# A change to a kernel

A Trainium2 kernel in Tile for eight cores. Each change is traced through the code before it is run; then its result is given, and at the end why.

## The inputs

From the reference program:

~~~python
kernel_name = 'mk_adaln_d1_jaxref_r8_0e0a1a'
~~~

The reference program's inputs, by name, type and shape, before any split over the cores:

~~~text
L0_attn_hidden_states: bfloat16 [32, 256, 128]
L0_attn_w_q: bfloat16 [32, 128]
L0_attn_w_k: bfloat16 [32, 128]
L0_attn_w_v: bfloat16 [32, 128]
L0_attn_w_o: bfloat16 [128, 32]
L0_attn_gate: bfloat16 [1]
L0_attn_memory: bfloat16 [32, 32]
L0_attn_memory_norm: bfloat16 [32]
L0_ffn_w_gate: bfloat16 [8, 128]
L0_ffn_W1: bfloat16 [8, 128, 512]
L0_ffn_b1: bfloat16 [8, 512]
L0_ffn_W2: bfloat16 [8, 512, 128]
L0_ffn_b2: bfloat16 [8, 128]
L0_c: bfloat16 [32, 128]
L0_wmod: bfloat16 [128, 768]
~~~

## The kernel

This version passes the check below. Lines that stand in the diff are not repeated here, as marked.

~~~python
# ... lines 1 to 4 stand in the diff
from concourse.replica_groups import get_dma_mask_from_physical, logical_to_physical_core_id
F32 = mybir.dt.float32
BF = mybir.dt.bfloat16
ALU = mybir.AluOpType
ACTF = mybir.ActivationFunctionType
AX = mybir.AxisListType
POOL = mybir.EngineType.Pool
SP = mybir.EngineType.SP
P = 128
LN_EPS = 1e-5
EPS = 1e-6
E = 8
def input_shard_spec():
    ax = ("core_a", "core_b", "hbm")
    return {"L0_attn_hidden_states": (ax, None, None), "L0_c": (ax, None)}
def route_to_root(arm):
    rank = arm.logical % 8
    base = arm.logical - rank
    phys = [logical_to_physical_core_id(base + r, arm.node_id_4) for r in range(8)]
    masks = [get_dma_mask_from_physical(p, phys[0]) for p in phys]
    root = PhysicalAddress.from_phys(phys[0], node_id=arm.node_id_4)
    return rank, root, masks[rank], sum(bin(m).count("1") for m in masks)
def kernel(tc, ins, outs):
    nc = tc.nc
    out = outs[0]
    x_d = ins["L0_attn_hidden_states"]
    with (
        tc.sbuf_pool(name="const", bufs=1) as cp,
        tc.sbuf_pool(name="work", bufs=2) as wp,
        tc.sbuf_pool(name="gel", bufs=8) as gp,
# ... lines 35 to 40 stand in the diff
            if not wide:
                return pf.tile(shape, dtype, name=name, tag="f")
# ... lines 43 to 50 stand in the diff
        wmod = cp.tile([P, 768], BF, name="wmod")
        c_sb = cp.tile([4, P], BF, name="c_sb")
        ident = cp.tile([P, P], BF, name="ident")
        mask = cp.tile([P, 2, 64], BF, name="mask")
        mem32 = cp.tile([32, 33], BF, name="mem32")
        wo4 = cp.tile([P, 4, 32], BF, name="wo4")
        gate_bc = cp.tile([P, 1], BF, name="gate_bc")
        wg_sb = cp.tile([E, P], BF, name="wg_sb")
        b1_sb = cp.tile([E, 512], BF, name="b1_sb")
        b2_sb = cp.tile([E, P], BF, name="b2_sb")
        w1 = cp.tile([P, E, 512], BF, name="w1")
        w2 = cp.tile([P, E, 4, P], BF, name="w2")
        for b in range(2):
            nc.sync.dma_start(out=x_sb[0][:, b], in_=xv[:, b])
# ... lines 65 to 70 stand in the diff
        nc.sync.dma_start(out=x_sb[1][:], in_=xv[:, 2:4])
        nc.sync.dma_start(out=wo4[:], in_=ins["L0_attn_w_o"][:, :].unsqueeze(1).to_broadcast([P, 4, 32]))
        nc.sync.dma_start(out=wg_sb[:], in_=ins["L0_ffn_w_gate"][:, :])
        nc.sync.dma_start(out=b1_sb[:], in_=ins["L0_ffn_b1"][:, :])
        nc.sync.dma_start(out=b2_sb[:], in_=ins["L0_ffn_b2"][:, :])
        for lo, hi in ((0, 1), (1, 2), (2, 4), (4, 8)):
            nc.sync.dma_start(out=w1[:, lo:hi], in_=ins["L0_ffn_W1"][lo:hi].rearrange("e d h -> d e h"))
            nc.sync.dma_start(out=w2[:, lo:hi], in_=ins["L0_ffn_W2"][lo:hi].rearrange("e (p c) d -> p e c d", c=4))
        nc.vector.memset(ident[:], 1.0)
        nc.gpsimd.affine_select(out=ident[:], in_=ident[:], compare_op=ALU.is_equal, fill=0.0, base=0,
# ... lines 81 to 87 stand in the diff
        bmask = cp.tile([P, 4, P], BF, name="bmask")
        nc.vector.memset(bmask[:], 0.0)
        for g in range(4):
            nc.vector.memset(bmask[32 * g:32 * g + 32, g, :], 1.0)
        ones32 = cp.tile([32, 32], BF, name="ones32")
        nc.vector.memset(ones32[:], 1.0)
        am = [cp.tile([P, 2, 4, 2, 64], BF, name=f"am{ph}") for ph in range(2)]
        v1 = [cp.tile([P, 2, 2, 33], BF, name=f"v1{ph}") for ph in range(2)]
        for ph in range(2):
            nc.vector.memset(v1[ph][:, :, :, 32:33], 1.0)
        wog = cp.tile([P, 4, 2, P], BF, name="wog")
        nc.vector.memset(wog[:], 0.0)
        def stats(mv, src, lo, hi):
            st = wp.tile([P, 4, 6], F32, name="st")
            for g in range(lo, hi):
                nc.vector.bn_stats(out=st[:, g], in_=src(g))
            for g in range(lo, hi):
                nc.vector.bn_aggr(out=mv[:, g], in_=st[:, g])
        def rsqrt(rs, mv, lo, hi):
            ve = wp.tile([P, 4], F32, name="ve")
            nc.vector.tensor_scalar_add(ve[:, lo:hi], mv[:, lo:hi, 1], LN_EPS)
            nc.gpsimd.tensor_tensor(out=rs[:, lo:hi], in0=ve[:, lo:hi], in1=mhalf[:, lo:hi], op=ALU.pow)
        def moments(name):
            return cp.tile([P, 4, 2], F32, name="mv" + name), cp.tile([P, 4], F32, name="rs" + name)
        def x_tile(ph):
            return lambda g: x_sb[ph][:, g // 2, (g % 2) * P:(g % 2 + 1) * P]
        def normalize(eng, dst, src, mv, rs, g):
            eng.tensor_scalar(out=dst[:, g], in0=src(g), scalar1=mv[:, g, 0:1], scalar2=rs[:, g:g + 1],
                              op0=ALU.subtract, op1=ALU.mult)
        def transposes(n, bb, name, wide):
            t_ps = ps([P, 2, P], BF, name, wide)
            for j in range(2):
                nc.tensor.transpose(t_ps[:, j], n[:, 2 * bb + j], ident[:])
            return t_ps
        def modulate(h, t_ps, ph, i, bb, act):
            b = 2 * ph + bb
            dst, src = h[:, bb], t_ps[:]
            if i == 0:
                dst = dst.rearrange("d a q -> d (a q)").rearrange("d (h j q) -> d j h q", h=2, j=2)
                src = src.rearrange("d j (h q) -> d j h q", h=2)
            if act:
                nc.scalar.activation(out=dst, in_=src, func=ACTF.Identity, scale=modT[:, i + 1, b:b + 1], bias=modT[:, i, b:b + 1])
            else:
                nc.vector.tensor_scalar(out=dst, in0=src, scalar1=modT[:, i + 1, b:b + 1], scalar2=modT[:, i, b:b + 1],
                                        op0=ALU.mult, op1=ALU.add)
        def scores(pr, wide):
            qs, qB, ks = pr
            a = []
            for hk, hq in ((0, 0), (0, 1), (1, 1)):
                t = ps([P, 4, 64], F32, "a", wide)
# ... lines 138 to 152 stand in the diff
            for g in range(4):
                for hh in range(2):
                    nc.tensor.matmul(mn[:, 1, g], lhsT=am[ph][:, hh, g], rhs=v1[ph][:, hh, g // 2], start=hh == 0, stop=hh == 1)
            return mn
        def combine(mn):
            dn = wp.tile([P, 2, 4], F32, name="dn")
            nc.vector.tensor_scalar_max(dn[:], mn[:, :, :, 32], EPS)
            rd = wp.tile([P, 2, 4], F32, name="rd")
            nc.vector.reciprocal(rd[:], dn[:])
            cmb = wp.tile([P, 4, 2, 32], BF, name="cmb")
            nc.vector.tensor_tensor(out=cmb[:].rearrange("p g t e -> p t g e"), in0=mn[:, :, :, 0:32],
                                    in1=rd[:].unsqueeze(3).to_broadcast([P, 2, 4, 32]), op=ALU.mult)
            return cmb
        def residual_start(ph, wide):
            x2 = []
            for bb in range(2):
                x2_ps = ps([P, 2, P], F32, "x2", wide)
# ... lines 170 to 187 stand in the diff
            for g in range(4):
# ... lines 189 to 223 stand in the diff
            kp = ps([P, 2, P], F32, "kp")
            for bb in range(2):
                for g in (2 * bb, 2 * bb + 1):
                    nc.tensor.matmul(qp[32 * g:32 * g + 32], lhsT=wT[:, 0:32], rhs=h[:, g // 2, :, g % 2],
                                     start=True, stop=True, tile_position=(0, 32 * g))
                nc.tensor.matmul(kp[64 * bb:64 * bb + 64], lhsT=wT[:, 32:96], rhs=h[:, bb],
                                 start=True, stop=True, tile_position=(0, 64 * bb))
            vp = ps([P, 2, 2, 32], F32, "vp")
            for bb in range(2):
                for hh in range(2):
                    nc.tensor.matmul(vp[:, hh, bb], lhsT=h[:, bb, hh].rearrange("d j q -> d (j q)"), rhs=wT[:, 96:128],
                                     start=True, stop=True)
            yield
            qe = wp.tile([P, P], F32, name="qe")
            nc.vector.tensor_scalar_min(qe[:], qp[:], 0.0)
            ke = wp.tile([P, 2, P], F32, name="ke")
            nc.scalar.activation(out=ke[:], in_=kp[:], func=ACTF.Relu, scale=-1.0)
            nc.scalar.activation(out=qe[:], in_=qe[:], func=ACTF.Exp)
            nc.scalar.activation(out=ke[:], in_=ke[:], func=ACTF.Exp, scale=-1.0)
            yield
            qs = cp.tile([P, P], BF, name=f"qs{ph}")
            nc.vector.scalar_tensor_tensor(out=qs[:], in0=qp[:], scalar=0.0, in1=qe[:], op0=ALU.max, op1=ALU.add)
            qB = cp.tile([P, 4, P], BF, name=f"qB{ph}")
            qeng = nc.gpsimd if ph else nc.vector
            qeng.tensor_tensor(out=qB[:], in0=qs[:].unsqueeze(1).to_broadcast([P, 4, P]), in1=bmask[:], op=ALU.mult)
            ks = cp.tile([P, 2, P], BF, name=f"ks{ph}")
            for hh in range(2):
                nc.vector.scalar_tensor_tensor(out=ks[:, hh], in0=kp[:, hh], scalar=0.0, in1=ke[:, hh], op0=ALU.max, op1=ALU.add)
            yield
            nc.vector.tensor_scalar_mul(v1[ph][:, :, :, 0:32], vp[:], gl[:])
            yield qs, qB, ks
        x2f = lambda x2: (lambda g: x2[g // 2][:, g % 2])
        cT_ps = ps([P, 4], F32, "cT_ps")
        nc.tensor.matmul(cT_ps[:], lhsT=c_sb[:], rhs=ident[0:4, 0:4], start=True, stop=True)
        ns_ps = ps([32, 1], F32, "ns_ps")
        nc.tensor.matmul(ns_ps[:], lhsT=ones32[:], rhs=mem32[:, 32:33], start=True, stop=True)
        mvA, rsA = moments("A")
        stats(mvA, x_tile(0), 0, 2)
        rsqrt(rsA, mvA, 0, 2)
        hc = cp.tile([P, 4], F32, name="hc")
# ... lines 264 to 271 stand in the diff
        nc.vector.scalar_tensor_tensor(out=silT[:], in0=th_c[:], scalar=1.0, in1=hc[:], op0=ALU.add, op1=ALU.mult)
        modT_ps = ps([P, 5, 4], F32, "modT_ps")
        for i, j in enumerate((0, 1, 3, 4, 2)):
            nc.tensor.matmul(modT_ps[:, i], lhsT=wmod[:, j * P:(j + 1) * P], rhs=silT[:], start=True, stop=True)
        n1A = wp.tile([P, 4, P], BF, name="n1")
        for g in range(2):
            normalize(nc.vector, n1A, x_tile(0), mvA, rsA, g)
        tA0 = transposes(n1A, 0, "hT_ps", True)
        wT_ps = ps([P, 96], BF, "wT_ps")
        nc.tensor.transpose(wT_ps[:], wst[:], ident[0:96, 0:96])
        modT = cp.tile([P, 4, 4], F32, name="modT")
        nc.vector.tensor_copy(out=modT[:, 0::2], in_=modT_ps[:, 0:4:2])
# ... lines 284 to 433 stand in the diff
                              pid=root.pnc, routing_id=root.rid, dma_engine_mask=mask_)
                if rank == 0:
# ... lines 436 to 470 stand in the diff
            for k in range(n):
                gelu(k)
                if k >= 1:
# ... lines 474 to 480 stand in the diff
~~~

## The check

Each version is built for the chip and then run in the instruction-level simulator with its race detector on. The run must end, and the outputs must be finite and agree with the reference within bounds. A version can fail by a data race, a semaphore race, a deadlock, NaN or inf, wrong values, a read of memory that it has not written, or a refusal by the build. The simulator fills memory that was never written with NaN and refuses most reads of bytes that still belong to an earlier tile. Tile gives a tile its slot at its first write; tiles of one tag take their slots in the order in which the code first writes them, while other ready work may be reordered; a deadlock over slots is found when the kernel is built. The race detector takes semaphore waits and drains, with what follows from them, as order. Queue order serves between TensorE's matmuls and transposes, except in the row-tile case below; on another engine it does not order a compute instruction's write after an earlier compute instruction's read, whatever the distance. It also counts as data races, when nothing orders them, two engines on one PSUM bank and 32-partition quadrant, reads included; two matmuls from different row tiles of one tiling mode into one bank and quadrant; and two Pool instructions in which different Q7 cores both read or both write the same 16 partitions, the cores being counted from each operand's start partition. A wait on an engine's compute instruction covers its earlier compute instructions. Most reads of SBUF or PSUM bytes last written under another tensor's name are refused, padding included.

## Change 1, to the kernel above

~~~diff
--- before.py
+++ after.py
@@ -1,4 +1,3 @@
-from contextlib import ExitStack
 from concourse import bass, mybir
 from concourse.libnrt import PhysicalAddress
 from concourse.masks import make_identity
@@ -35,6 +34,7 @@
         tc.psum_pool(name="pl1", bufs=3) as pl1,
         tc.psum_pool(name="py", bufs=2) as py,
         tc.psum_pool(name="pf", bufs=3) as pf,
+        tc.manual_schedule(),
     ):
         turn = [0]
         def ps(shape, dtype, name, wide=True):
@@ -43,8 +43,6 @@
             pool, tag = [(pf, "f"), (pl1, "hp"), (py, "yp"), (pf, "f"), (pl1, "hp"), (py, "yp"), (pf, "f"), (pl1, "hp")][turn[0] % 8]
             turn[0] += 1
             return pool.tile(shape, dtype, name=name, tag=tag)
-        front = ExitStack()
-        front.enter_context(tc.manual_schedule())
         xv = x_d[:, :, :].rearrange("b (p j) d -> p b (j d)", j=2)
         x_sb = [cp.tile([P, 2, 256], BF, name=f"x_sb{ph}") for ph in range(2)]
         wst = cp.tile([96, P], BF, name="wst")
@@ -65,6 +63,7 @@
         nc.scalar.dma_start(out=c_sb[:], in_=ins["L0_c"][:, :])
         nc.scalar.dma_start(out=wmod[:], in_=ins["L0_wmod"][:, :])
         nc.scalar.preload_act_table(ACTF.Exp)
+        nc.scalar.dma_start(out=gate_bc[:], in_=ins["L0_attn_gate"][:].unsqueeze(0).to_broadcast([P, 1]))
         nc.sync.dma_start(out=wst[0:32], in_=ins["L0_attn_w_q"][:, :])
         nc.sync.dma_start(out=wst[32:64], in_=ins["L0_attn_w_k"][:, :])
         nc.sync.dma_start(out=wst[64:96], in_=ins["L0_attn_w_v"][:, :])
@@ -81,7 +80,6 @@
                                 pattern=[[-1, P]], channel_multiplier=1)
         nc.gpsimd.dma_start(out=mem32[:, 32:33], in_=ins["L0_attn_memory_norm"][:].unsqueeze(1))
         nc.gpsimd.dma_start(out=mem32[:, 0:32], in_=ins["L0_attn_memory"][:, :])
-        nc.gpsimd.dma_start(out=gate_bc[:], in_=ins["L0_attn_gate"][:].unsqueeze(0).to_broadcast([P, 1]))
         nc.vector.memset(mask[:], 1.0)
         mhalf = cp.tile([P, 4], F32, name="mhalf")
         nc.vector.memset(mhalf[:], -0.5)
@@ -138,15 +136,15 @@
                 nc.tensor.matmul(t[:], lhsT=ks[:, hk], rhs=qB[:, :, 64 * hq:64 * hq + 64], start=True, stop=True)
                 a.append(t)
             return a
-        def masked(ph, a, act):
+        def masked(ph, a, eng):
             mb = mask[:].unsqueeze(1).to_broadcast([P, 2, 2, 64])
             for k, (hk, hq) in enumerate(((0, 0), (1, 1))):
                 nc.vector.tensor_tensor(out=am[ph][:, hk, :, hq].rearrange("p (b j) q -> p b j q", b=2),
                                         in0=a[2 * k][:].rearrange("p (b j) q -> p b j q", b=2), in1=mb, op=ALU.mult)
-            if act:
+            if eng is nc.scalar:
                 nc.scalar.copy(out=am[ph][:, 0, :, 1], in_=a[1][:])
             else:
-                nc.vector.tensor_copy(out=am[ph][:, 0, :, 1], in_=a[1][:])
+                eng.tensor_copy(out=am[ph][:, 0, :, 1], in_=a[1][:])
         def readout(ph, pr, wide):
             mn = ps([P, 2, 4, 33], F32, "mn", wide)
             nc.tensor.matmul(mn[:, 0], lhsT=pr[0][:], rhs=memB[:], start=True, stop=True)
@@ -170,18 +168,24 @@
                 nc.tensor.matmul(x2_ps[:], lhsT=ident[:], rhs=x_sb[ph][:, bb], start=True, stop=False)
                 x2.append(x2_ps)
             return x2
-        def residual(ph, cmb, x2, wide):
-            ct = wp.tile([P, 2, P], BF, name="ct")
+        def residual_T(cmb, wide):
             ct_ps = ps([P, 2, P], BF, "ct_ps", wide)
             for bb in range(2):
                 nc.tensor.transpose(ct_ps[:, bb], cmb[:, 2 * bb:2 * bb + 2].rearrange("p j t e -> p (j t e)"), ident[:])
+            return ct_ps
+        def residual_copy(ct_ps):
+            ct = wp.tile([P, 2, P], BF, name="ct")
             nc.vector.tensor_copy(out=ct[:], in_=ct_ps[:])
+            return ct
+        def residual(ph, ct, x2):
             for bb in range(2):
                 nc.tensor.matmul(x2[bb][:], lhsT=ct[:, bb], rhs=wog[:, 2 * ph + bb], start=False, stop=True)
-        def router(h2, wide):
+        def logits(h2, wide):
             lg_ps = ps([P, 4, E], F32, "lg_ps", wide)
             for g in range(4):
-                nc.tensor.matmul(lg_ps[:, g], lhsT=h2[:, g // 2, g % 2], rhs=wgT[:], start=True, stop=True)
+                nc.tensor.matmul(lg_ps[:, g], lhsT=h2[:, g // 2, g % 2], rhs=st["wgT"][:], start=True, stop=True)
+            return lg_ps
+        def router(lg_ps):
             lg = wp.tile([P, 4, E], F32, name="lg")
             nc.vector.tensor_copy(out=lg[:], in_=lg_ps[:])
             t8 = wp.tile([P, 4, 8], F32, name="t8")
@@ -189,35 +193,45 @@
                 nc.vector.max(out=t8[:, g], in_=lg[:, g])
             dl = wp.tile([P, 4, E], F32, name="dl")
             nc.vector.tensor_tensor(out=dl[:], in0=lg[:], in1=t8[:, :, 0:1].to_broadcast([P, 4, E]), op=ALU.subtract)
-            er = wp.tile([P, 4, E], F32, name="er")
+            cw = wp.tile([P, 4, E], F32, name="cw")
+            nc.vector.tensor_tensor(out=cw[:], in0=lg[:], in1=t8[:, :, 1:2].to_broadcast([P, 4, E]), op=ALU.is_ge)
+            yield
             th = wp.tile([P, 4, E], F32, name="th")
             nc.scalar.activation(out=th[:], in_=dl[:], func=ACTF.Tanh, scale=0.5)
+            yield
             nc.vector.tensor_scalar(out=th[:], in0=th[:], scalar1=-0.5, scalar2=0.5, op0=ALU.mult, op1=ALU.add)
+            er = wp.tile([P, 4, E], F32, name="er")
             nc.vector.reciprocal(er[:], th[:])
             nc.vector.tensor_scalar_add(er[:], er[:], -1.0)
-            cw = wp.tile([P, 4, E], F32, name="cw")
-            nc.vector.tensor_tensor(out=cw[:], in0=lg[:], in1=t8[:, :, 1:2].to_broadcast([P, 4, E]), op=ALU.is_ge)
+            yield
             se = wp.tile([P, 4], F32, name="se")
             nc.vector.reduce_sum(out=se[:], in_=er[:], axis=AX.X)
+            nc.vector.tensor_tensor(out=cw[:], in0=cw[:], in1=er[:], op=ALU.mult)
             ri = wp.tile([P, 4], F32, name="ri")
             nc.vector.reciprocal(ri[:], se[:])
-            nc.vector.tensor_tensor(out=cw[:], in0=cw[:], in1=er[:], op=ALU.mult)
             nc.vector.tensor_tensor(out=cw[:], in0=cw[:], in1=ri[:].unsqueeze(2).to_broadcast([P, 4, E]), op=ALU.mult)
-            return cw
-        def bias_start(cw):
             cwb = wp.tile([P, 4, E], BF, name="cwb")
-            nc.vector.tensor_copy(out=cwb[:], in_=cw[:])
+            nc.gpsimd.tensor_copy(out=cwb[:], in_=cw[:])
+            yield cw, cwb
+        def bias_T(cwb):
             cwT_ps = ps([E, 4, P], BF, "cwT_ps", False)
             for g in range(4):
                 nc.tensor.transpose(cwT_ps[:, g], cwb[:, g], ident[:])
+            return cwT_ps
+        def bias_copy(cwT_ps):
             cwT = wp.tile([E, 4, P], BF, name="cwT")
             nc.vector.tensor_copy(out=cwT[:], in_=cwT_ps[:])
+            return cwT
+        def bias_mm(cwT):
             bb_ps = ps([P, 4, P], F32, "bb_ps", False)
             for g in range(4):
                 nc.tensor.matmul(bb_ps[:, g], lhsT=cwT[:, g], rhs=b2_sb[:], start=True, stop=True)
-            acc = wp.tile([P, 4, P], F32, name="acc")
-            nc.vector.tensor_copy(out=acc[:], in_=bb_ps[:])
-            return acc
+            return bb_ps
+        def bias_fold(bb_ps, ph, x2s):
+            t = wp.tile([P, 2, 2, P], F32, name="gbb")
+            gv = gb[:, 2 * ph:2 * ph + 2].unsqueeze(2).to_broadcast([P, 2, 2, P])
+            nc.vector.tensor_tensor(out=t[:], in0=bb_ps[:].rearrange("p (b j) d -> p b j d", b=2), in1=gv, op=ALU.mult)
+            nc.gpsimd.tensor_tensor(out=x2s[:], in0=x2s[:], in1=t[:], op=ALU.add)
         def project(ph, hs):
             h = hs[:].rearrange("d b a q -> d b (a q)").rearrange("d b (h j q) -> d b h j q", h=2, j=2)
             qp = ps([P, P], F32, "qp")
@@ -264,8 +278,6 @@
         nc.vector.tensor_scalar_mul(hc[:], cT_ps[:], 0.5)
         th_c = cp.tile([P, 4], F32, name="th_c")
         nc.scalar.activation(out=th_c[:], in_=hc[:], func=ACTF.Tanh)
-        tg = cp.tile([P, 1], F32, name="tg")
-        nc.scalar.activation(out=tg[:], in_=gate_bc[:], func=ACTF.Tanh, scale=0.5)
         stats(mvA, x_tile(0), 2, 4)
         rsqrt(rsA, mvA, 2, 4)
         silT = cp.tile([P, 4], BF, name="silT")
@@ -284,150 +296,217 @@
         nc.vector.tensor_scalar_add(modT[:, 1::2], modT_ps[:, 1:4:2], 1.0)
         hA = wp.tile([P, 2, 2, P], BF, name="hT")
         modulate(hA, tA0, 0, 0, 0, True)
+        wT = cp.tile([P, P], BF, name="wT")
+        nc.vector.tensor_copy(out=wT[:, 0:64], in_=wT_ps[:, 0:64])
         for g in range(2, 4):
             normalize(nc.vector, n1A, x_tile(0), mvA, rsA, g)
         tA1 = transposes(n1A, 1, "hT_ps", True)
-        sg = cp.tile([P, 1], F32, name="sg")
-        nc.vector.tensor_scalar(out=sg[:], in0=tg[:], scalar1=0.5, scalar2=0.5, op0=ALU.mult, op1=ALU.add)
-        wT = cp.tile([P, P], BF, name="wT")
-        nc.vector.tensor_copy(out=wT[:, 0:64], in_=wT_ps[:, 0:64])
         nc.vector.tensor_copy(out=wT[:, 64:128], in_=wT_ps[:, 32:96])
         modulate(hA, tA1, 0, 0, 1, False)
+        tg = cp.tile([P, 1], F32, name="tg")
+        nc.scalar.activation(out=tg[:], in_=gate_bc[:], func=ACTF.Tanh, scale=0.5)
         gaa = cp.tile([P, 4], F32, name="gaa")
         nc.scalar.activation(out=gaa[:], in_=modT_ps[:, 4], func=ACTF.Abs, scale=2.0)
+        gas = cp.tile([P, 4], F32, name="gas")
+        nc.vector.tensor_scalar(out=gas[:], in0=modT_ps[:, 4], scalar1=0.0, scalar2=-0.5, op0=ALU.is_ge, op1=ALU.add)
+        rep32 = cp.tile([32, 4, 32], BF, name="rep32")
+        nc.gpsimd.tensor_copy(out=rep32[:], in_=ident[0:32, 0:32].unsqueeze(1).to_broadcast([32, 4, 32]))
+        gl = cp.tile([P, 1], F32, name="gl")
+        nc.gpsimd.tensor_scalar(out=gl[:], in0=tg[:], scalar1=-0.5, scalar2=0.5, op0=ALU.mult, op1=ALU.add)
+        sg = cp.tile([P, 1], F32, name="sg")
+        nc.gpsimd.tensor_scalar(out=sg[:], in0=tg[:], scalar1=0.5, scalar2=0.5, op0=ALU.mult, op1=ALU.add)
+        gaT = cp.tile([P, 4], F32, name="gaT")
+        nc.vector.scalar_tensor_tensor(out=gaT[:], in0=gaa[:], scalar=0.5, in1=gas[:], op0=ALU.max, op1=ALU.mult)
+        gm = cp.tile([32, 1], F32, name="gm")
+        nc.vector.scalar_tensor_tensor(out=gm[:], in0=ns_ps[:], scalar=EPS, in1=sg[0:32], op0=ALU.is_ge, op1=ALU.mult)
+        nc.gpsimd.tensor_scalar_mul(mem32[:, 0:32], mem32[:, 0:32], gm[:])
         nc.gpsimd.affine_select(out=mask[:], in_=mask[:], compare_op=ALU.is_ge, fill=0.0, base=63,
                                 pattern=[[1, 2], [1, 64]], channel_multiplier=-1)
         nc.gpsimd.affine_select(out=mask[0:64], in_=mask[0:64], compare_op=ALU.is_ge, fill=0.0, base=0,
                                 pattern=[[0, 2], [1, 64]], channel_multiplier=-1)
-        for ph in range(2):
-            nc.gpsimd.memset(am[ph][:, 1, :, 0], 0.0)
         pA = project(0, hA)
         next(pA)
-        gl = cp.tile([P, 1], F32, name="gl")
-        nc.vector.tensor_scalar(out=gl[:], in0=tg[:], scalar1=-0.5, scalar2=0.5, op0=ALU.mult, op1=ALU.add)
-        gm = cp.tile([32, 1], F32, name="gm")
-        nc.vector.scalar_tensor_tensor(out=gm[:], in0=ns_ps[:], scalar=EPS, in1=sg[0:32], op0=ALU.is_ge, op1=ALU.mult)
-        gas = cp.tile([P, 4], F32, name="gas")
-        nc.vector.tensor_scalar(out=gas[:], in0=modT_ps[:, 4], scalar1=0.0, scalar2=-0.5, op0=ALU.is_ge, op1=ALU.add)
-        nc.vector.tensor_scalar_mul(mem32[:, 0:32], mem32[:, 0:32], gm[:])
-        gaT = cp.tile([P, 4], F32, name="gaT")
-        nc.vector.scalar_tensor_tensor(out=gaT[:], in0=gaa[:], scalar=0.5, in1=gas[:], op0=ALU.max, op1=ALU.mult)
-        rep32 = cp.tile([32, 4, 32], BF, name="rep32")
-        nc.vector.tensor_copy(out=rep32[:], in_=ident[0:32, 0:32].unsqueeze(1).to_broadcast([32, 4, 32]))
         woG = cp.tile([P, 4, P], BF, name="woG")
-        def scale_wo(b):
-            nc.scalar.activation(out=woG[:, b], in_=wo4[:].rearrange("p r e -> p (r e)"), func=ACTF.Identity, scale=gaT[:, b:b + 1])
+        mvB, rsB = moments("B")
+        stB = wp.tile([P, 4, 6], F32, name="st")
+        nc.vector.bn_stats(out=stB[:, 0], in_=x_tile(1)(0))
         next(pA)
-        mvB, rsB = moments("B")
-        stats(mvB, x_tile(1), 0, 4)
-        rsqrt(rsB, mvB, 0, 4)
+        for g in range(1, 4):
+            nc.vector.bn_stats(out=stB[:, g], in_=x_tile(1)(g))
+        mem_ps = ps([P, 33], F32, "mem_ps")
+        nc.tensor.matmul(mem_ps[:], lhsT=rep32[:].rearrange("p r k -> p (r k)"), rhs=mem32[:], start=True, stop=True)
+        memB = cp.tile([P, 4, 33], BF, name="memB")
+        nc.vector.tensor_tensor(out=memB[:], in0=mem_ps[:].unsqueeze(1).to_broadcast([P, 4, 33]),
+                                in1=bmask[:, :, 0:33], op=ALU.mult)
+        nc.gpsimd.memset(am[0][:, 1, :, 0], 0.0)
         next(pA)
         projA = next(pA)
         for b in range(4):
-            scale_wo(b)
-        mem_ps = ps([P, 33], F32, "mem_ps")
-        nc.tensor.matmul(mem_ps[:], lhsT=rep32[:].rearrange("p r k -> p (r k)"), rhs=mem32[:], start=True, stop=True)
+            nc.scalar.activation(out=woG[:, b], in_=wo4[:].rearrange("p r e -> p (r e)"), func=ACTF.Identity, scale=gaT[:, b:b + 1])
         aA = scores(projA, True)
-        memB = cp.tile([P, 4, 33], BF, name="memB")
-        nc.vector.tensor_tensor(out=memB[:], in0=mem_ps[:].unsqueeze(1).to_broadcast([P, 4, 33]),
-                                in1=bmask[:, :, 0:33], op=ALU.mult)
-        masked(0, aA, True)
+        masked(0, aA, nc.scalar)
         wog_ps = ps([P, 4, P], BF, "wog_ps")
+        mnA = readout(0, projA, True)
         for b in range(4):
             nc.tensor.transpose(wog_ps[:, b], woG[:, b], ident[:])
-        mnA = readout(0, projA, True)
         x2A = residual_start(0, True)
         nc.scalar.copy(out=wog[64:128, :, 1], in_=wog_ps[64:128])
         nc.scalar.copy(out=wog[0:64, :, 0], in_=wog_ps[0:64])
+        for g in range(4):
+            nc.vector.bn_aggr(out=mvB[:, g], in_=stB[:, g])
+        rsqrt(rsB, mvB, 0, 4)
         n1B = wp.tile([P, 4, P], BF, name="n1")
-        for g in range(2):
+        cmbA = combine(mnA)
+        nc.gpsimd.memset(am[1][:, 1, :, 0], 0.0)
+        hB = wp.tile([P, 2, 2, P], BF, name="hT")
+        ct_ps = residual_T(cmbA, True)
+        normalize(nc.vector, n1B, x_tile(1), mvB, rsB, 0)
+        ctA = residual_copy(ct_ps)
+        residual(0, ctA, x2A)
+        normalize(nc.vector, n1B, x_tile(1), mvB, rsB, 1)
+        tB = transposes(n1B, 0, "hT_ps", True)
+        modulate(hB, tB, 1, 0, 0, True)
+        mv2A, rs2A = moments("2A")
+        stats(mv2A, x2f(x2A), 0, 2)
+        rsqrt(rs2A, mv2A, 0, 2)
+        for g in range(2, 4):
             normalize(nc.vector, n1B, x_tile(1), mvB, rsB, g)
-        cmbA = combine(mnA)
-        normalize(nc.vector, n1B, x_tile(1), mvB, rsB, 2)
-        residual(0, cmbA, x2A, True)
-        normalize(nc.vector, n1B, x_tile(1), mvB, rsB, 3)
-        hB = wp.tile([P, 2, 2, P], BF, name="hT")
-        for bb in range(2):
-            modulate(hB, transposes(n1B, bb, "hT_ps", True), 1, 0, bb, True)
-        mv2A, rs2A = moments("2A")
-        for lo in (0, 2):
-            stats(mv2A, x2f(x2A), lo, lo + 2)
-            rsqrt(rs2A, mv2A, lo, lo + 2)
+        tB = transposes(n1B, 1, "hT_ps", True)
+        modulate(hB, tB, 1, 0, 1, True)
+        stats(mv2A, x2f(x2A), 2, 4)
+        rsqrt(rs2A, mv2A, 2, 4)
         pB = project(1, hB)
         next(pB)
-        next(pB)
-        g4_ps = ps([4, P], F32, "g4_ps")
-        nc.tensor.matmul(g4_ps[:], lhsT=silT[:], rhs=wmod[:, 5 * P:6 * P], start=True, stop=True)
-        b1_ps = ps([P, 4, E], BF, "b1_ps")
-        for c in range(4):
-            nc.tensor.transpose(b1_ps[:, c], b1_sb[:, c::4], ident[0:E, 0:E])
-        nc.scalar.preload_act_table(ACTF.Gelu)
         n2A = wp.tile([P, 4, P], BF, name="n2")
         h2A = wp.tile([P, 2, 2, P], BF, name="h2T")
         for g in range(2):
             normalize(nc.vector, n2A, x2f(x2A), mv2A, rs2A, g)
-        modulate(h2A, transposes(n2A, 0, "h2T_ps", True), 0, 2, 0, True)
+        next(pB)
+        nc.scalar.preload_act_table(ACTF.Gelu)
+        t2 = transposes(n2A, 0, "h2T_ps", True)
         for g in range(2, 4):
             normalize(nc.vector, n2A, x2f(x2A), mv2A, rs2A, g)
+        b1_ps = ps([P, 4, E], BF, "b1_ps")
+        for c in range(4):
+            nc.tensor.transpose(b1_ps[:, c], b1_sb[:, c::4], ident[0:E, 0:E])
+        modulate(h2A, t2, 0, 2, 0, False)
+        t2 = transposes(n2A, 1, "h2T_ps", True)
         b1T = cp.tile([P, 4, E], F32, name="b1T")
         nc.vector.tensor_copy(out=b1T[:], in_=b1_ps[:])
-        modulate(h2A, transposes(n2A, 1, "h2T_ps", True), 0, 2, 1, False)
-        wgT_ps = ps([P, E], BF, "wgT_ps")
-        nc.tensor.transpose(wgT_ps[:], wg_sb[:], ident[0:E, 0:E])
-        wgT = cp.tile([P, E], BF, name="wgT")
-        nc.vector.tensor_copy(out=wgT[:], in_=wgT_ps[:])
-        next(pB)
-        projB = next(pB)
-        front.close()
+        modulate(h2A, t2, 0, 2, 1, False)
         every = cp.tile([P, 4, 8, 256], BF, name="every")
-        cwA = router(h2A, False)
-        x2sA = wp.tile([P, 2, 2, P], F32, name="x2s")
-        for bb in range(2):
-            nc.vector.tensor_copy(out=x2sA[:, bb], in_=x2A[bb][:])
-        accA = bias_start(cwA)
-        aB = scores(projB, False)
-        masked(1, aB, False)
-        mnB = readout(1, projB, False)
-        cmbB = combine(mnB)
-        x2B = residual_start(1, False)
-        residual(1, cmbB, x2B, False)
-        mv2B, rs2B = moments("2B")
-        for lo in (0, 2):
-            stats(mv2B, x2f(x2B), lo, lo + 2)
-            rsqrt(rs2B, mv2B, lo, lo + 2)
-        x2sB = wp.tile([P, 2, 2, P], F32, name="x2s")
-        for bb in range(2):
-            nc.vector.tensor_copy(out=x2sB[:, bb], in_=x2B[bb][:])
-        n2B = wp.tile([P, 4, P], BF, name="n2")
-        for g in range(4):
-            normalize(nc.vector, n2B, x2f(x2B), mv2B, rs2B, g)
-        h2B = wp.tile([P, 2, 2, P], BF, name="h2T")
-        for bb in range(2):
-            modulate(h2B, transposes(n2B, bb, "h2T_ps", False), 1, 2, bb, False)
-        cwB = router(h2B, False)
-        accB = bias_start(cwB)
-        sel = cp.tile([4, 4, P], BF, name="sel")
-        nc.vector.tensor_copy(out=sel[:], in_=ident[0:4, 0:4].unsqueeze(2).to_broadcast([4, 4, P]))
-        g4 = cp.tile([4, P], BF, name="g4")
-        g4a = cp.tile([4, P], F32, name="g4a")
-        nc.scalar.activation(out=g4a[:], in_=g4_ps[:], func=ACTF.Abs, scale=2.0)
-        g4s = cp.tile([4, P], F32, name="g4s")
-        nc.vector.tensor_scalar(out=g4s[:], in0=g4_ps[:], scalar1=0.0, scalar2=-0.5, op0=ALU.is_ge, op1=ALU.add)
-        nc.vector.scalar_tensor_tensor(out=g4[:], in0=g4a[:], scalar=0.5, in1=g4s[:], op0=ALU.max, op1=ALU.mult)
-        gb_ps = ps([P, 4, P], F32, "gb_ps", False)
-        for b in range(4):
-            nc.tensor.matmul(gb_ps[:, b], lhsT=sel[:, b, :], rhs=g4[:], start=True, stop=True)
+        x2s = [wp.tile([P, 2, 2, P], F32, name="x2s") for ph in range(2)]
+        acc = [wp.tile([P, 4, P], F32, name="acc") for ph in range(2)]
         gb = cp.tile([P, 4, P], F32, name="gb")
-        nc.vector.tensor_copy(out=gb[:], in_=gb_ps[:])
-        st = {0: (h2A, x2sA, cwA, accA), 1: (h2B, x2sB, cwB, accB)}
+        st = {"h2": {0: h2A}, "cw": {}}
+        def beside():
+            v = {}
+            def w_gate():
+                v["wgT_ps"] = ps([P, E], BF, "wgT_ps", False)
+                nc.tensor.transpose(v["wgT_ps"][:], wg_sb[:], ident[0:E, 0:E])
+                st["wgT"] = cp.tile([P, E], BF, name="wgT")
+                nc.vector.tensor_copy(out=st["wgT"][:], in_=v["wgT_ps"][:])
+                next(pB)
+                st["pB"] = next(pB)
+            def start_router(ph):
+                v["r"] = router(v["lg"])
+                next(v["r"])
+            def end_router(ph):
+                st["cw"][ph], v["cwb"] = next(v["r"])
+            def x2_copy(ph, x2):
+                for bb in range(2):
+                    nc.vector.tensor_copy(out=x2s[ph][:, bb], in_=x2[bb][:])
+            def gate_b():
+                g4_ps = ps([4, P], F32, "g4_ps", False)
+                nc.tensor.matmul(g4_ps[:], lhsT=silT[:], rhs=wmod[:, 5 * P:6 * P], start=True, stop=True)
+                g4n = cp.tile([4, P], F32, name="g4n")
+                nc.vector.tensor_scalar(out=g4n[:], in0=g4_ps[:], scalar1=-0.25, scalar2=None, op0=ALU.min)
+                g4s = cp.tile([4, P], F32, name="g4s")
+                nc.vector.tensor_scalar(out=g4s[:], in0=g4_ps[:], scalar1=0.0, scalar2=None, op0=ALU.is_ge)
+                g4p = cp.tile([4, P], F32, name="g4p")
+                nc.vector.scalar_tensor_tensor(out=g4p[:], in0=g4_ps[:], scalar=0.25, in1=g4s[:], op0=ALU.max, op1=ALU.mult)
+                nc.gpsimd.tensor_scalar(out=g4s[:], in0=g4s[:], scalar1=-1.0, scalar2=1.0, op0=ALU.mult, op1=ALU.add)
+                nc.gpsimd.tensor_tensor(out=g4n[:], in0=g4n[:], in1=g4s[:], op=ALU.mult)
+                v["g4"] = cp.tile([4, P], BF, name="g4")
+                nc.gpsimd.tensor_tensor(out=v["g4"][:], in0=g4p[:], in1=g4n[:], op=ALU.add)
+                v["sel"] = cp.tile([4, 4, P], BF, name="sel")
+                nc.gpsimd.tensor_copy(out=v["sel"][:], in_=ident[0:4, 0:4].unsqueeze(2).to_broadcast([4, 4, P]))
+            def gate_b_mm():
+                gb_ps = ps([P, 4, P], F32, "gb_ps", False)
+                for b in range(4):
+                    nc.tensor.matmul(gb_ps[:, b], lhsT=v["sel"][:, b, :], rhs=v["g4"][:], start=True, stop=True)
+                nc.vector.tensor_copy(out=gb[:], in_=gb_ps[:])
+            def put(k, f):
+                v[k] = f()
+            mv2B, rs2B = moments("2B")
+            n2B = wp.tile([P, 4, P], BF, name="n2")
+            h2B = wp.tile([P, 2, 2, P], BF, name="h2T")
+            st["h2"][1] = h2B
+            return [
+                (0, w_gate),
+                (1, lambda: x2_copy(0, x2A)),
+                (1, lambda: put("lg", lambda: logits(h2A, False))),
+                (2, lambda: start_router(0)),
+                (3, lambda: next(v["r"])),
+                (3, lambda: put("a", lambda: scores(st["pB"], False))),
+                (4, lambda: next(v["r"])),
+                (5, lambda: end_router(0)),
+                (6, lambda: masked(1, v["a"], nc.vector)),
+                (8, lambda: put("mn", lambda: readout(1, st["pB"], False))),
+                (9, lambda: put("cT", lambda: bias_T(v["cwb"]))),
+                (10, lambda: put("cmb", lambda: combine(v["mn"]))),
+                (11, lambda: st.update(cwT0=bias_copy(v["cT"]))),
+                (12, lambda: put("ct_ps", lambda: residual_T(v["cmb"], False))),
+                (13, lambda: put("ct", lambda: residual_copy(v["ct_ps"]))),
+                (14, lambda: put("x2", lambda: residual_start(1, False))),
+                (14, lambda: residual(1, v["ct"], v["x2"])),
+                (15, lambda: stats(mv2B, x2f(v["x2"]), 0, 2)),
+                (15, lambda: rsqrt(rs2B, mv2B, 0, 2)),
+                (16, lambda: stats(mv2B, x2f(v["x2"]), 2, 4)),
+                (16, lambda: rsqrt(rs2B, mv2B, 2, 4)),
+                (18, lambda: [normalize(nc.vector, n2B, x2f(v["x2"]), mv2B, rs2B, g) for g in range(0, 2)]),
+                (19, lambda: [normalize(nc.vector, n2B, x2f(v["x2"]), mv2B, rs2B, g) for g in range(2, 4)]),
+                (19, lambda: x2_copy(1, v["x2"])),
+                (20, lambda: put("t0", lambda: transposes(n2B, 0, "h2T_ps", False))),
+                (21, lambda: modulate(h2B, v["t0"], 1, 2, 0, False)),
+                (21, lambda: put("t1", lambda: transposes(n2B, 1, "h2T_ps", False))),
+                (22, lambda: modulate(h2B, v["t1"], 1, 2, 1, False)),
+                (24, lambda: put("lg", lambda: logits(h2B, False))),
+                (25, lambda: start_router(1)),
+                (27, lambda: next(v["r"])),
+                (28, lambda: next(v["r"])),
+                (29, lambda: end_router(1)),
+                (32, gate_b),
+                (35, gate_b_mm),
+                (36, lambda: put("bb", lambda: bias_mm(st["cwT0"]))),
+                (37, lambda: bias_fold(v["bb"], 0, x2s[0])),
+                (39, lambda: put("cT", lambda: bias_T(v["cwb"]))),
+                (41, lambda: put("cwT", lambda: bias_copy(v["cT"]))),
+                (43, lambda: put("bb", lambda: bias_mm(v["cwT"]))),
+                (45, lambda: bias_fold(v["bb"], 1, x2s[1])),
+            ]
         ov = out[:, :, :].rearrange("(r b) (p j) d -> b p r (j d)", b=4, j=2)
-        def ship(cc, ph, bb, x2s, acc):
+        pre = {1: wp.tile([P, 4, P], F32, name="pre")}
+        def prepare(ph):
+            fo = wp.tile([P, 2, 2, P], F32, name="fo")
+            gv = gb[:, 2 * ph:2 * ph + 2].unsqueeze(2).to_broadcast([P, 2, 2, P])
+            nc.vector.tensor_tensor(out=fo[:], in0=acc[ph][:].rearrange("p (b j) d -> p b j d", b=2), in1=gv, op=ALU.mult)
+            nc.vector.tensor_tensor(out=pre[ph][:], in0=fo[:].rearrange("p b j d -> p (b j) d"),
+                                    in1=x2s[ph][:].rearrange("p b j d -> p (b j) d"), op=ALU.add)
+        def ship(cc, ph, bb, yp):
             b = 2 * ph + bb
-            fo = wp.tile([P, 2, P], F32, name="fo")
-            nc.vector.tensor_tensor(out=fo[:], in0=acc[:, 2 * bb:2 * bb + 2],
-                                    in1=gb[:, b].unsqueeze(1).to_broadcast([P, 2, P]), op=ALU.mult)
+            t = wp.tile([P, 2, P], F32, name="t")
+            rows, rest = (2 * bb, 2 * bb + 2), pre.get(ph)
+            if yp is None:
+                nc.vector.tensor_tensor(out=t[:], in0=acc[ph][:, rows[0]:rows[1]], in1=gb[:, b].unsqueeze(1).to_broadcast([P, 2, P]),
+                                        op=ALU.mult)
+                rest = x2s[ph][:].rearrange("p b j d -> p (b j) d")
+            for j in range(2 if yp is not None else 0):
+                g = 2 * bb + j
+                nc.vector.scalar_tensor_tensor(out=t[:, j], in0=yp[:, g], scalar=st["cw"][ph][:, g, E - 1:E], in1=gb[:, b],
+                                               op0=ALU.mult, op1=ALU.mult)
             ob = cp.tile([P, 2, P], BF, name=f"ob{b}")
-            nc.vector.tensor_tensor(out=ob[:], in0=fo[:], in1=x2s[:, bb], op=ALU.add)
+            nc.vector.tensor_tensor(out=ob[:], in0=t[:], in1=rest[:, rows[0]:rows[1]], op=ALU.add)
             for arm in tc.SwitchCoreId([POOL, SP], n=256):
                 rank, root, mask_, arrivals = route_to_root(arm)
                 cc.remote_dma(every[:, b, rank], ob[:].rearrange("p j d -> p (j d)"), remote_sem=cc.sems[b],
@@ -436,35 +515,41 @@
                     cc.wait_inc(cc.sems[b], arrivals, acquire=[every[:, b]])
                     nc.sync.dma_start(out=ov[b], in_=every[:, b])
         with tc.collective(replica_groups=[list(range(8))], shared_outs=[every[:]], sems=4) as cc:
-            steps = [(ph, e, c) for ph in range(2) for e in range(E) for c in range(4)]
+            steps = [(ph, e, c, (0, 1)) for ph in range(2) for e in range(E) for c in range(4)][:-4]
+            steps += [(1, E - 1, c, (bb,)) for bb in range(2) for c in range(4)]
             hps, gs, yps = {}, {}, {}
+            def tiles(k):
+                bbs = steps[k][3]
+                return slice(2 * bbs[0], 2 * bbs[-1] + 2)
             def layer1(k):
-                ph, e, c = steps[k]
-                h2 = st[ph][0]
+                ph, e, c, bbs = steps[k]
                 hps[k] = pl1.tile([P, 4, P], F32, name="hp", tag="hp")
-                nc.tensor.matmul(hps[k][:], lhsT=w1[:, e, c::4], rhs=h2[:].rearrange("d b j p -> d (b j) p"), start=True, stop=True)
+                nc.tensor.matmul(hps[k][:, tiles(k)], lhsT=w1[:, e, c::4],
+                                 rhs=st["h2"][ph][:].rearrange("d b j p -> d (b j) p")[:, tiles(k)], start=True, stop=True)
             def gelu(k):
-                ph, e, c = steps[k]
+                ph, e, c, bbs = steps[k]
                 gs[k] = gp.tile([P, 4, P], BF, name="g")
-                nc.scalar.activation(out=gs[k][:], in_=hps.pop(k)[:], func=ACTF.Gelu, bias=b1T[:, c, e:e + 1])
+                nc.scalar.activation(out=gs[k][:, tiles(k)], in_=hps.pop(k)[:, tiles(k)], func=ACTF.Gelu, bias=b1T[:, c, e:e + 1])
             def layer2(k):
-                ph, e, c = steps[k]
+                ph, e, c, bbs = steps[k]
                 if c == 0:
-                    yps[ph, e] = py.tile([P, 4, P], F32, name="yp", tag="yp")
-                for g in range(4):
-                    nc.tensor.matmul(yps[ph, e][:, g], lhsT=gs[k][:, g], rhs=w2[:, e, c], start=c == 0 and g == 0, stop=c == 3 and g == 3)
+                    yps[ph, e, bbs] = py.tile([P, 4, P], F32, name="yp", tag="yp")
+                yp = yps[ph, e, bbs]
+                ts = range(2 * bbs[0], 2 * bbs[-1] + 2)
+                for g in ts:
+                    nc.tensor.matmul(yp[:, g], lhsT=gs[k][:, g], rhs=w2[:, e, c], start=c == 0 and g == ts[0],
+                                     stop=c == 3 and g == ts[-1])
                 del gs[k]
-            def accumulate(k):
-                ph, e, c = steps[k]
-                if c < 3:
-                    return
-                h2, x2s, cw, acc = st[ph]
-                yp = yps.pop((ph, e))
-                for g in range(4):
-                    nc.vector.scalar_tensor_tensor(out=acc[:, g], in0=yp[:, g], scalar=cw[:, g, e:e + 1],
-                                                   in1=acc[:, g], op0=ALU.mult, op1=ALU.add)
-                    if e == E - 1 and g % 2:
-                        ship(cc, ph, g // 2, x2s, acc)
+            def accumulate(ph, e, gr):
+                yp = yps[ph, e, (0, 1)]
+                for g in gr:
+                    cw = st["cw"][ph][:, g, e:e + 1]
+                    if e == 0:
+                        nc.vector.tensor_scalar_mul(acc[ph][:, g], yp[:, g], cw)
+                    else:
+                        nc.vector.scalar_tensor_tensor(out=acc[ph][:, g], in0=yp[:, g], scalar=cw, in1=acc[ph][:, g],
+                                                       op0=ALU.mult, op1=ALU.add)
+            side = beside()
             n = len(steps)
             layer1(0)
             layer1(1)
@@ -474,7 +559,17 @@
                     layer2(k - 1)
                 if k + 2 < n:
                     layer1(k + 2)
-                if k >= 1:
-                    accumulate(k - 1)
+                while side and side[0][0] <= k:
+                    side.pop(0)[1]()
+                ph, e, r = (k - 5) // 32, (k - 5) % 32 // 4, (k - 5) % 4
+                if k >= 5 and (ph, e) != (1, E - 1):
+                    if r < 2:
+                        accumulate(ph, e, (2 * r, 2 * r + 1))
+                    elif (ph, e, r) == (1, E - 2, 2):
+                        prepare(1)
+                if k in (47, 51):
+                    ship(cc, 0, (k - 47) // 4, None)
+                if k == n - 4:
+                    ship(cc, 1, 0, yps[1, E - 1, (0,)])
             layer2(n - 1)
-            accumulate(n - 1)
+            ship(cc, 1, 1, yps[1, E - 1, (1,)])
~~~

### Trace

1. Hunks in order.
 - The import of `ExitStack` goes. `tc.manual_schedule()` moves into the outer `with`, so it covers the whole kernel; `front` and `front.close()` go.
 - The `gate_bc` load moves from the Pool queue to the scalar queue.
 - `masked` takes an engine. `residual`, `router` and `bias_start` are split; `bias_fold` adds bias times gate into `x2s`.
 - `tg`, `sg`, `gl`, `gm`, `gas`, `gaT`, `rep32` and the `mem32` scaling move, some to Pool. The `am` memsets are split and the transposes into `wog_ps` follow `readout`.
 - The second half becomes a list `beside()` keyed by `k`, with tag "f" tiles.
 - `acc` starts at expert 0. The last four steps become eight half-width ones, keyed `(0,)` and `(1,)`. `ship` is rewritten and its calls move.

2. Does the rotation of `ps` still hand out banks that come free? Wide calls, modulo 8: cT f, ns hp, modT yp, tA0 f, wT hp, tA1 yp, qp f, kp hp, vp f, mem hp, a0 yp, a1 f, a2 hp, wog yp, mn f, x2A[0] hp, x2A[1] f, ct hp, tB0 yp, tB1 f, qpB hp, kpB yp, vpB f, t2 hp, b1 f, second t2 hp. At the first t2, hp holds x2A[0], qpB and t2, exactly three. At b1, f holds x2A[1], vpB and b1, exactly three. The second t2 follows `modulate(h2A, t2, 0, 2, 0, False)`, the last read of the first one.

3. What happens to hp as the loop starts? x2A[0] lives to `x2_copy(0, x2A)` at k=1. qpB lives to the third `next(pB)`, inside `w_gate` at k=0. `layer1(0)` takes the one free slot, so `layer1(1)` finds none until `gelu(0)`, which the code writes later. Is this a cycle? `gelu(0)` runs on ScalarE and needs only `layer1(0)` and `b1T`, both earlier. TensorE waits, `gelu(0)` frees the slot, and `layer1(1)` takes it. `layer1(2)` then waits for `gelu(1)`, which needs only `layer1(1)`; `w_gate` issues nothing on ScalarE before it. The transpose of `wg_sb` follows, its copy lets VectorE reach `qs`, and qpB goes. With per-engine queues there is no cycle. A builder that insisted on one global order would stop at `layer1(1)`; the printed lines do not say what `manual_schedule` enforces, so this remains a risk.

4. Can the three f slots deadlock in the side list?
 - k=0: `wgT_ps` takes b1's slot after the `b1T` copy; vpB goes with the `v1` write.
 - k=1: `x2_copy` frees x2A[1], then `lg` is written and is copied out at k=2.
 - k=3: `scores` takes all three; `masked` at k=6 frees them, and nothing allocates between.
 - k=8 `mn` and k=9 `cwT_ps` are read at 10 and 11; `ct_ps` at 12 is read at 13.
 - k=14: two x2 tiles, last read at k=19; t0 and t1 at 20 and 21 find slots.
 - From k=24 on, lg, g4, gb and bb are each read soon after being written. No count exceeds three.

5. And yp? `layer2(0)` at k=1 starts with kpB's last reads issued at k=0. Expert e is accumulated at k=4e+5 and 4e+6, and expert e+2 is first written at k=4e+9. The `(0,)` tile starts at k=61, after expert 5's reads at 57 and 58. The `(1,)` tile starts at k=65, after expert 6's reads at 61 and 62.

6. Are generator states taken in the right order? `router` yields after the `is_ge`, after the tanh, after `er`, and then with `cw, cwb`. Calls come at k=2, 3, 4, 5. `accumulate(0, 0, (0, 1))` at k=5 follows the side loop in the same trip, so `st["cw"][0]` exists. The second router runs at 25, 27, 28, 29; phase 1 first needs its weights at k=37. `h2B` is complete at k=22 and `layer1(32)` is issued at k=30. `cwb` of phase 0 is read at k=9 before it is replaced at 29. `st` inside `stats` is local and does not hide the dictionary.

7. Do the new indices meet? Steps number 60+8=68. First trip: k=5 gives (0,0,0). Middle: k=33 gives (0,7,0) and k=37 gives (1,0,0). At k=63, k-5=58 gives (1,6,2), so `prepare(1)` follows the accumulations at 61 and 62. At k=64 `layer2(63)` precedes `ship(cc, 1, 0, ...)`. At 65 to 67 the expert is 7 and is excluded. `layer2(67)` precedes the last ship. Half tiles: `tiles(60)` is 0:2 and `tiles(64)` is 2:4; matmul, gelu and `layer2` use the same slices, so unwritten halves are never read.

8. Does the split accumulation clear bits wrongly? Start is set for c=0 on `ts[0]`, which clears the bank; the next tile overwrites where bits are clear, then adds, as the Trainium skill's PSUM page states. Each half has its own tile, so one group's start cannot clear the other's.

9. Is the value unchanged? Before: (bias + sum)·gate + x2. Now x2s gains bias·gate at k=37 or 45, after `gb` at 35, and `ship` adds the expert sum times the gate. For phase 1, `pre` holds experts 0 to 6 and t holds expert 7. `acc[:, g]` is first written by `tensor_scalar_mul` at e=0, so no NaN is read. The new gate: for g≥0, max(g,.25); otherwise min(g,-.25). The earlier max(|2g|,.5)·±.5 gives the same.

10. Legality of operands: every Pool instruction added reads SBUF only (`tg`, `ident`, `mem32`, `gm`, `g4s`, `g4n`, `g4p`, `cw`, `x2s`, `t`). `ns_ps`, `g4_ps` and `bb_ps` are read by VectorE. The VectorE additions have one PSUM tensor each: `yp` with `gb`, `bb_ps` with `gv`. Partition starts are 0, so no Q7 shift arises.

11. Are all bytes of `am` and `mem32` written first? `am[0][:, 1, :, 0]` is zeroed before `scores`, `am[1]`'s before k=8; `masked` writes the other three quarters. `gm` needs `sg`, written by Pool just before. `wT` has both halves before `project(0, hA)`. `gate_bc` is loaded before `tg`.

12. Could the root's wait starve Pool work? Rank 0 waits for arrivals in `ship` from k=47. The last Pool compute is `bias_fold` at k=45, so nothing that other cores need stands behind the wait. The sems remain one per b, with ships at b=0,1,2,3. Whether `SwitchCoreId` and the collective are allowed under manual scheduling does not appear in the printed lines.

13. Weighing: no certain fault appears. The riskiest new access is `layer1(1)`'s first write into hp while x2A[0] and qpB hold two slots; `gelu(0)`, which depends only on `layer1(0)` and `b1T`, releases the third. A pass is forecast; a build-time slot deadlock is the main alternative.

Verdict before the run: it passes the check (chance of passing: 74 in 100).

### Result

The version passed the check.

## Why change 1 passed

A near version read memory that it had not written, or went out of bounds:

~~~text
concourse.bass_interp.WorkerFailure: Worker process crashed during simulation: 1 (exit code 1), 2 (exit code 1), 3 (exit code 1), 4 (exit code 1), 5 (exit code 1), 6 (exit code 1), 7 (exit code 1), 8 (exit code 1)
Worker 1 raised RuntimeError: Attempt to read data for sbuf tensor gb_422 (id: 83) accessed memory that's uninitialized
(The other workers' errors are in this exception's `raised`, and on stderr.)
~~~

From that version to this one (the hunks that bear on the fault; one other is left out):

~~~diff
--- before.py
+++ after.py
@@ -477,15 +477,15 @@
                 (28, lambda: next(v["r"])),
                 (29, lambda: end_router(1)),
-                (30, gate_b),
-                (32, gate_b_mm),
-                (33, lambda: put("bb", lambda: bias_mm(v["cwT"]))),
-                (33, lambda: bias_fold(v["bb"], 0, x2s[0])),
-                (34, lambda: put("cT", lambda: bias_T(v["cwb"]))),
-                (36, lambda: put("cwT", lambda: bias_copy(v["cT"]))),
-                (38, lambda: put("bb", lambda: bias_mm(v["cwT"]))),
-                (38, lambda: bias_fold(v["bb"], 1, x2s[1])),
+                (32, gate_b),
+                (35, gate_b_mm),
+                (36, lambda: put("bb", lambda: bias_mm(st["cwT0"]))),
+                (37, lambda: bias_fold(v["bb"], 0, x2s[0])),
+                (39, lambda: put("cT", lambda: bias_T(v["cwb"]))),
+                (41, lambda: put("cwT", lambda: bias_copy(v["cT"]))),
+                (43, lambda: put("bb", lambda: bias_mm(v["cwT"]))),
+                (45, lambda: bias_fold(v["bb"], 1, x2s[1])),
             ]
         ov = out[:, :, :].rearrange("(r b) (p j) d -> b p r (j d)", b=4, j=2)
-        pre = [wp.tile([P, 4, P], F32, name="pre") for ph in range(2)]
+        pre = {1: wp.tile([P, 4, P], F32, name="pre")}
         def prepare(ph):
             fo = wp.tile([P, 2, 2, P], F32, name="fo")
@@ -497,10 +497,15 @@
             b = 2 * ph + bb
             t = wp.tile([P, 2, P], F32, name="t")
-            for j in range(2):
+            rows, rest = (2 * bb, 2 * bb + 2), pre.get(ph)
+            if yp is None:
+                nc.vector.tensor_tensor(out=t[:], in0=acc[ph][:, rows[0]:rows[1]], in1=gb[:, b].unsqueeze(1).to_broadcast([P, 2, P]),
+                                        op=ALU.mult)
+                rest = x2s[ph][:].rearrange("p b j d -> p (b j) d")
+            for j in range(2 if yp is not None else 0):
                 g = 2 * bb + j
                 nc.vector.scalar_tensor_tensor(out=t[:, j], in0=yp[:, g], scalar=st["cw"][ph][:, g, E - 1:E], in1=gb[:, b],
                                                op0=ALU.mult, op1=ALU.mult)
             ob = cp.tile([P, 2, P], BF, name=f"ob{b}")
-            nc.vector.tensor_tensor(out=ob[:], in0=t[:], in1=pre[ph][:, 2 * bb:2 * bb + 2], op=ALU.add)
+            nc.vector.tensor_tensor(out=ob[:], in0=t[:], in1=rest[:, rows[0]:rows[1]], op=ALU.add)
             for arm in tc.SwitchCoreId([POOL, SP], n=256):
                 rank, root, mask_, arrivals = route_to_root(arm)
@@ -559,10 +564,10 @@
                 ph, e, r = (k - 5) // 32, (k - 5) % 32 // 4, (k - 5) % 4
                 if k >= 5 and (ph, e) != (1, E - 1):
-                    if e < E - 1 and r < 2:
+                    if r < 2:
                         accumulate(ph, e, (2 * r, 2 * r + 1))
-                    elif e == E - 2 and r == 2:
-                        prepare(ph)
-                    elif e == E - 1 and r < 2:
-                        ship(cc, ph, r, yps[ph, e, (0, 1)])
+                    elif (ph, e, r) == (1, E - 2, 2):
+                        prepare(1)
+                if k in (47, 51):
+                    ship(cc, 0, (k - 47) // 4, None)
                 if k == n - 4:
                     ship(cc, 1, 0, yps[1, E - 1, (0,)])
~~~

The easiest break is the order in which `gb` is written and first read. `gb` gets its only write in `gate_b_mm`, by `nc.vector.tensor_copy(out=gb[:], in_=gb_ps[:])`, and its readers are `bias_fold`, `prepare` and `ship`.

In the near version `elif e == E - 2 and r == 2:` called `prepare(ph)` for phase 0 too. There (k - 5) = 26, so k = 31, while `(32, gate_b_mm)` came one trip later. The code therefore read `gb` before its only write, which is the message: tensor `gb_422` "accessed memory that's uninitialized". The message does not name the reading instruction; `prepare(0)` is the only use of `gb` written before k = 32.

This version keeps `prepare` for phase 1 only, through `elif (ph, e, r) == (1, E - 2, 2):` at k = 63. `gate_b_mm` is at 35, `bias_fold` at 37 and 45, and phase 0 ships at 47 and 51 with `yp` None, so it needs no `pre[0]`. Every `gb` read follows its write.

The same order keeps the bias: phase 0's fold at 37 precedes its ship at 47, and phase 1's at 45 precedes `prepare(1)` at 63. The near version's `prepare(0)` also preceded its fold at 33 and would have lost that bias (not run). The deciding rule is the checker's refusal of unwritten reads, shown by the message.

On a chip. No chip run of this version is shown, and a pass in the simulator leaves that open.

The trace in hindsight. The forecast was right. Steps 7 and 9 decide it: `prepare(1)` at k = 63, and `bias_fold` at "k=37 or 45, after `gb` at 35". Neither lists every `gb` reader, and step 13 names the hp slots instead as the riskiest access.

Step 12 is false: "Rank 0 waits for arrivals in `ship` from k=47". As called here, `cc.wait_inc` only declares a coming count and holds no engine; rank 0's later accesses to `every[:, b]`, here the `ov[b]` DMA, wait for it. Pool could not have been held there.

The pass settles step 3's doubt about `layer1(1)` and step 12's doubt about `SwitchCoreId` under manual scheduling; both rested on builder behaviour not printed.

To carry over. When work is moved into a list keyed by loop trip, compute for each shared tile the trip of its only write and of every reader, for each phase separately, and check that the write comes first.
